# A change to a kernel

A Trainium2 kernel in raw Bass. Each change is traced through the code before it is run; then its result is given, and at the end why.

## The inputs

The reference program's inputs, by name, type and shape:

~~~text
x: float32 [16, 256, 512]
ctx_512: float32 [16, 256, 128]
L0_attn_Wq: float32 [3, 512, 512]
L0_attn_Wk: float32 [3, 512, 512]
L0_attn_Wv: float32 [3, 512, 512]
L0_attn_fc_w: float32 [512, 512]
L0_attn_fc_b: float32 [512]
L0_xattn_Wq: float32 [512, 512]
L0_xattn_Wkv_expand: float32 [1024, 128]
L0_xattn_Wout: float32 [512, 512]
L0_ffn_gate_w: float32 [64, 512]
L0_ffn_w_gate: float32 [64, 512, 352]
L0_ffn_w_up: float32 [64, 512, 352]
L0_ffn_w_down: float32 [64, 352, 512]
L0_ffn_sh_gate: float32 [704, 512]
L0_ffn_sh_up: float32 [704, 512]
L0_ffn_sh_down: float32 [512, 704]
~~~

## The kernel

This version passes the check below. Parts that the changes do not touch are left out, as marked.

~~~python
import math
from contextlib import ExitStack
import concourse.bass as bass
from concourse import mybir
F32 = mybir.dt.float32
F16 = mybir.dt.float16
U32 = mybir.dt.uint32
ALU = mybir.AluOpType
ACT = mybir.ActivationFunctionType
AX = mybir.AxisListType
P = 128
B, N, E = 16, 256, 512
T = B * N
H = 3
NH, HD, L = 16, 32, 128
NX, F, TOPK, CAP = 64, 352, 6, 128
FS = 2 * F
EC = E // P
NB = N // P
FC = 3
F_START = [0, P, F - P]
SC6 = 6
S_START = [0, P, 2 * P, 3 * P, 4 * P, FS - P]
EPS = 1e-5
W_SCALE = 64.0
SLOTS = NX * CAP
DUMMY = T
NO_SLOT = 16384.0
PASSES = [(0, 0), (0, 1), (1, 0)]
class Memory:
    def __init__(self, nc, stack):
        self.nc, self.stack = nc, stack
    def sb(self, name, shape, dt):
        return self.stack.enter_context(self.nc.sbuf_tensor(name, shape, dt))
    def ps(self, name, shape, dt):
        return self.stack.enter_context(self.nc.psum_tensor(name, shape, dt))
    def sem(self, name):
        return self.nc.alloc_semaphore(name)
def own_wait(eng, taken):
    eng.sem_inc(taken, 1)
def inverse_root(dve, link, out, variance, tmp):
    v, bits, t = tmp[:, 0], tmp[:, 1], tmp[:, 2]
    link(dve.tensor_scalar(v, variance, EPS, None, ALU.add))
    link(dve.tensor_scalar(bits.bitcast(U32), v.bitcast(U32), 1, None, ALU.logical_shift_right))
    link(dve.tensor_scalar(out.bitcast(U32), bits.bitcast(U32), -1.0, float(0x5F3759DF), ALU.mult, ALU.add))
    for _ in range(3):
        link(dve.tensor_tensor(t, out, out, ALU.mult))
        link(dve.scalar_tensor_tensor(t, t, -0.5, v, ALU.mult, ALU.mult))
        link(dve.scalar_tensor_tensor(out, t, 1.5, out, ALU.add, ALU.mult))
def build(nc, x, xT, ctxT, wq, wk, wv, fcT, fcb, xwqT, wkvT, woutT, gateT, w_gate, w_up, w_down,
          sgT, suT, sdT, out):
    x2_d = nc.dram_tensor("x2_rows", (T + CAP, E), F32).ap()
    x2T_d = nc.dram_tensor("x2_transposed", (T // P, P, 2 * EC * P), F16).ap()
    table_d = nc.dram_tensor("slot_table", (SLOTS, 2), U32).ap()
    moe_d = nc.dram_tensor("expert_sums", (T + CAP, E), F32).ap()
    with ExitStack() as outer:
# ... lines 57 to 64 left out
        with ExitStack() as s:
            mem = Memory(nc, s)
            w = dict(
                A=mem.sb("A_split", [P, 2, H, EC, E], F16),
                M=mem.sb("M_split", [P, 2, H, EC, E], F16),
# ... lines 70 to 93 left out
def prepare(nc, mem, ident, w, z_cols, wq, wk, wv, fcT, fcb, xwqT, wkvT, woutT, gateT):
    NSTAGE = 4
# ... lines 96 to 105 left out
    def rows(a):
        return a.rearrange("(c p) n -> p c n", p=P)
# ... lines 108 to 116 left out
    folds = [(kind, h, c) for h in range(H) for kind in ("M", "A") for c in range(EC)]
    def operands_split(kind, h):
        return 2 + 3 * h if kind == "M" else 4 + 3 * h
    staged = [mem.sem(f"staged{k}") for k in range(NSTAGE)]
    high = mem.sem("weight_high_half")
    low = mem.sem("weight_low_half")
    folded = mem.sem("folded")
    fold_high = mem.sem("fold_high_half")
    fold_low = mem.sem("fold_low_half")
    const = mem.sem("constants")
    bias_in = mem.sem("bias_loaded")
    def at(n):
        src, dst, cols = items[n]
        st = stage[:, n % NSTAGE, 0:cols]
        return st.rearrange("p (c n) -> p c n", c=src.shape[1]), dst
    with nc.Block() as block:
        @block.sync
        def _(sp):
            for n in range(len(items)):
                if n >= NSTAGE:
                    sp.wait_ge(low, n - NSTAGE + 1)
                sp.dma_start(at(n)[0], items[n][0]).then_inc(staged[n % NSTAGE], 16)
            sp.dma_start(w["bias"][:, :], fcb.rearrange("(a n) -> a n", a=1).broadcast_to([P, E]))\
              .then_inc(bias_in, 16)
            sp.wait_ge(bias_in, 16)
        @block.gpsimd
        def _(pool):
            step = mem.sem("pool_const_step")
            done = [0]
            def then_wait(ins):
                ins.then_inc(step, 1)
                done[0] += 1
                pool.wait_ge(step, done[0])
            then_wait(pool.memset(ident[:, :], 0.0))
            pool.affine_select(out=ident[:, :], in_=ident[:, :], compare_op=ALU.not_equal, fill=1.0,
                               base=0, pattern=[[-1, P]], channel_multiplier=1).then_inc(const, 1)
            pool.memset(w["zeros"][:, :], 0.0).then_inc(const, 1)
            then_wait(pool.memset(w["causal"][:, :], 0.0))
            pool.affine_select(out=w["causal"][:, P:N], in_=w["causal"][:, P:N], compare_op=ALU.is_ge,
                               fill=-1e30, base=0, pattern=[[-1, P]], channel_multiplier=1)\
                .then_inc(const, 1)
            then_wait(pool.memset(w["pick"][:, :, :], 0.0))
            for r in range(4):
                then_wait(pool.affine_select(
                    out=w["pick"][:, :, :], in_=w["pick"][:, :, :], compare_op=ALU.not_equal, fill=-1.0,
                    base=-32 * r, pattern=[[-1, EC], [0, P]], channel_multiplier=1))
            pool.memset(w["ones"][:, :], 1.0).then_inc(const, 1)
            then_wait(pool.memset(w["before"][:, :], 0.0))
            pool.affine_select(out=w["before"][:, :], in_=w["before"][:, :], compare_op=ALU.is_ge,
                               fill=1.0, base=0, pattern=[[-1, P]], channel_multiplier=1).then_inc(const, 1)
            pool.iota(w["iota"][:, :], pattern=[[1, NX]], base=0, channel_multiplier=0,
                      allow_small_or_imprecise_dtypes=True).then_inc(const, 1)
            pool.iota(w["first"][:, :], pattern=[[CAP, NX]], base=0, channel_multiplier=0,
                      allow_small_or_imprecise_dtypes=True).then_inc(const, 1)
            pool.iota(w["token"][:, :], pattern=[[P, NB]], base=0, channel_multiplier=1,
                      allow_small_or_imprecise_dtypes=True).then_inc(const, 1)
            then_wait(pool.iota(empty_id[:, :], pattern=[[0, NX]], base=DUMMY, channel_multiplier=1,
                                allow_small_or_imprecise_dtypes=True))
            then_wait(pool.memset(w["empty"][:, :, :].bitcast(F32), 0.0))
            pool.tensor_copy(w["empty"][:, :, 0], empty_id[:, :]).then_inc(const, 1)
            pool.wait_ge(const, 9)
        @block.scalar
        def _(act):
            def split(n):
                act.wait_ge(staged[n % NSTAGE], 16 * (n // NSTAGE + 1))
                src, dst = at(n)
                act.activation(dst(0), src, ACT.Copy, scale=W_SCALE).then_inc(high, 1)
            n = 0
            for j, (kind, h, c) in enumerate(folds):
                while n < min(len(items), operands_split(kind, h) + (c + 1) // 2):
                    split(n)
                    n += 1
                act.wait_ge(folded, j + 1)
                act.activation(w[kind][:, 0, h, c, :], bank[j % 4][:, :], ACT.Copy,
                               scale=1.0 / W_SCALE ** 2).then_inc(fold_high, 1)
            while n < len(items):
                split(n)
                n += 1
            act.wait_ge(high, len(items))
            act.wait_ge(fold_high, len(folds))
        @block.vector
        def _(dve):
            def split(n):
                dve.wait_ge(high, n + 1)
                src, dst = at(n)
                dve.scalar_tensor_tensor(dst(1), src, W_SCALE, dst(0), ALU.mult, ALU.subtract)\
                   .then_inc(low, 1)
            n = 0
            for j, (kind, h, c) in enumerate(folds):
                while n < min(len(items), operands_split(kind, h) + (c + 1) // 2):
                    split(n)
                    n += 1
                dve.wait_ge(fold_high, j + 1)
                dve.scalar_tensor_tensor(w[kind][:, 1, h, c, :], bank[j % 4][:, :], 1.0 / W_SCALE ** 2,
                                         w[kind][:, 0, h, c, :], ALU.mult, ALU.subtract)\
                   .then_inc(fold_low, 1)
            while n < len(items):
                split(n)
                n += 1
            dve.wait_ge(low, len(items))
            dve.wait_ge(fold_low, len(folds))
        @block.tensor
        def _(pe):
            for j, (kind, h, c) in enumerate(folds):
                pe.wait_ge(low, operands_split(kind, h))
                if j >= 4:
                    pe.wait_ge(fold_low, j - 3)
                left = (vs if kind == "M" else qs)
                right = fs if kind == "M" else ks
                k = 0
                for d in range(EC):
                    for a, b in PASSES:
                        moving = right[:, b, d, :] if kind == "M" else right[:, b, h, d, :]
                        last = pe.matmul(bank[j % 4][:, :], left[:, a, h, d, c * P:(c + 1) * P], moving,
                                         start=(k == 0), stop=(k == 3 * EC - 1))
                        k += 1
                last.then_inc(folded, 1)
BODY = [
    ("Y", 0, 0), ("TX", 0, 0), ("TX", 1, 0), ("Y", 0, 1), ("R", 0, 0), ("V", 0, 0), ("T", 0, 0),
    ("T", 1, 0), ("V", 0, 1), ("Q", 0, 0), ("Q", 1, 0), ("K", 0, 0), ("K", 1, 0), ("CT", 0, 0),
    ("RM", 0, 0), ("M", 0, 0), ("S", 0, 0), ("S", 0, 1), ("M", 1, 0), ("S1", 0, 0), ("RS", 0, 0),
    ("Y", 1, 0), ("M", 2, 0), ("S2", 0, 0), ("Y", 1, 1), ("M", 3, 0), ("V", 1, 0), ("MT", 0, 0),
    ("MT", 1, 0), ("S", 1, 0), ("S", 1, 1), ("S1", 1, 0), ("C", 0, 0), ("C", 1, 0), ("ST", 0, 0),
    ("V", 1, 1), ("S2", 1, 0), ("ST", 1, 0), ("P", 0, 0), ("Y", 2, 0), ("AV", 0, 0), ("ST", 2, 0),
    ("P", 1, 0), ("OM", 0, 0), ("Y", 2, 1), ("AV", 1, 0), ("ST", 3, 0), ("P", 2, 0), ("OM", 1, 0),
    ("V", 2, 0), ("AV", 2, 0), ("P", 3, 0), ("OM", 2, 0), ("V", 2, 1), ("AV", 3, 0), ("S", 2, 0),
    ("S", 2, 1), ("S1", 2, 0), ("OM", 3, 0), ("OUT", 0, 0), ("OUT", 1, 0), ("S2", 2, 0),
    ("LN2", 0, 0), ("O", 0, 0), ("O", 1, 0), ("LN1", 0, 0),
]
A_STEPS = {"Y", "V", "S", "S1", "S2", "O", "LN1"}
C_STEPS = {"TX", "R", "RM", "CT", "RS"}
RING_STEPS = {"Y", "V", "S", "O", "T", "Q", "K", "C", "MT", "AV", "OUT", "TX", "R", "CT"}
SPLIT_STEPS = {"Y", "V", "T", "Q", "K", "C", "TX"}
RING = 4
RING_A, RING_B, RING_C = 20, 16, 4
LINKS_A, LINKS_B, LINKS_C = 20, 18, 12
def done_before(i, per_a, per_b=0, per_c=0):
    if isinstance(i, int):
        return per_a * min(i, B) + per_b * min(max(i - 1, 0), B) + per_c * min(max(i - 2, 0), B)
    return i * (per_a + per_b + per_c) - (per_b + 2 * per_c)
def attend(nc, mem, ident, w, spare, x, xT, ctxT, x2_d, x2T_d, table_d, moe_d):
    x_in = mem.sb("x_in", [P, NB, E], F32)
    xT_in = mem.sb("xT_in", [P, EC, N], F32)
    c_in = mem.sb("ctx_in", [P, N], F32)
    xb = mem.sb("x_plus_bias", [P, NB, E], F32)
    xs = mem.sb("xT_split", [P, 2, EC, N], F16)
    cs = mem.sb("ctx_split", [P, 2, N], F16)
    e32 = mem.sb("exp_scores", [P, NB, N], F32)
    ws = mem.sb("weights_split", [P, 2, H, NB, N], F16)
    srow = mem.sb("score_rows", [P, NB, 4], F32)
    pre = mem.sb("pre_norm", [P, NB, E], F32)
    stats = mem.sb("stats", [P, NB, 6], F32)
    mv = mem.sb("mean_var", [P, NB, 2], F32)
    rstd = mem.sb("rstd", [P, NB], F32)
    root_tmp = mem.sb("root_tmp", [P, 3, NB], F32)
    x1 = mem.sb("x1", [P, NB, E], F32)
    x1s = mem.sb("x1T_split", [P, 2, EC, N], F16)
    q = mem.sb("q_split", [P, 2, EC, N], F16)
    k = mem.sb("k_split", [P, 2, EC, N], F16)
    cv = mem.sb("cv_split", [P, 2, NB, E], F16)
    mx = mem.sb("maxima", [P, NB, P], F32)
    mT = mem.sb("maxima_T", [P, N], F16)
    at_col = [0]
    def spare_cols(n):
        at_col[0] += n
        return spare[:, at_col[0] - n:at_col[0]]
    p32 = spare_cols(2 * 4 * (N + P)).rearrange("p (s r n) -> p s r n", s=2, r=4)
    ps = spare_cols(2 * 4 * (N + P)).bitcast(F16).rearrange("p (s a r n) -> p s a r n", s=2, a=2, r=4)
    v = spare_cols(H * NB * E).bitcast(F16).rearrange("p (a h t n) -> p a h t n", a=2, h=H, t=NB)
    os_ = spare_cols(EC * N).bitcast(F16).rearrange("p (a c n) -> p a c n", a=2, c=EC)
    x2s = spare_cols(NB * EC * P).bitcast(F16).rearrange("p (t a c n) -> p t a c n", t=NB, a=2, c=EC)
    hot = spare_cols(NB * TOPK * NX).rearrange("p (t k n) -> p t k n", t=NB, k=TOPK)
    hit = spare_cols(NB * TOPK * NX).rearrange("p (t k n) -> p t k n", t=NB, k=TOPK)
    y = spare_cols(EC * N).bitcast(F16).rearrange("p (a c n) -> p a c n", a=2, c=EC)
    pre2 = spare_cols(NB * E).rearrange("p (t n) -> p t n", t=NB)
    x2 = spare_cols(NB * E).rearrange("p (t n) -> p t n", t=NB)
    rden = mem.sb("inv_denominator", [P, N], F32)
    o32 = mem.sb("cross_out", [P, 2, N], F32)
    lg = mem.sb("logits", [P, NB, NX], F32)
    ex = mem.sb("exp_logits", [P, NB, NX], F32)
    top = mem.sb("top8", [P, NB, 8], F32)
    topi = mem.sb("top8_index", [P, NB, 8], U32)
    topf = mem.sb("top8_index_float", [P, NB, 8], F32)
    etop = mem.sb("exp_top8", [P, NB, 8], F32)
    rrow = mem.sb("router_rows", [P, NB, 4], F32)
    chosen = mem.sb("chosen", [P, NB, NX], F16)
    total = mem.sb("chosen_before", [P, NX], F16)
    over = mem.sb("over_capacity", [P, NB, NX], F32)
    slot = mem.sb("slots", [P, NB, NX], F32)
    slotk = mem.sb("slot_of_choice", [P, NB, TOPK], F32)
    sloti = mem.sb("slot_of_choice_int", [P, NB, TOPK], U32)
    rec = mem.sb("table_records", [P, NB, TOPK, 2], U32)
    bank = [mem.ps(f"ring{n}", [P, 512], F32) for n in range(RING)]
    quad = mem.ps("quad", [P, 4, 512], F32)
    xT_loaded, ctx_loaded, x_loaded = mem.sem("xT_loaded"), mem.sem("ctx_loaded"), mem.sem("x_loaded")
    xT_split, ctx_split_, xb_ready = mem.sem("xT_split_done"), mem.sem("ctx_split_done"), mem.sem("xb_ready")
    full = mem.sem("ring_full")
    high = mem.sem("ring_high_half")
    free = mem.sem("ring_free")
    smax = mem.sem("score_max")
    sexp = mem.sem("score_exp")
    whigh = mem.sem("attention_weight_high")
    wready = mem.sem("attention_weights_ready")
    ln1, ln2 = mem.sem("x1_ready"), mem.sem("x2_ready")
    quad_full = mem.sem("quad_full")
    quad_max = mem.sem("quad_max")
    pexp = mem.sem("quad_exp")
    pmask = mem.sem("causal_masked")
    phigh = mem.sem("p_high_half")
    pready = mem.sem("p_ready")
    ohigh = mem.sem("cross_out_high")
    oready = mem.sem("cross_out_ready")
    x2_stored, x2T_stored = mem.sem("x2_stored"), mem.sem("x2T_stored")
    filled, slots_empty = mem.sem("dram_filled"), mem.sem("slots_empty")
    rmax, rexp = mem.sem("router_max"), mem.sem("router_exp")
    chosen_ready = mem.sem("chosen_ready")
    rec_ready = mem.sem("records_ready")
    scattered = mem.sem("records_scattered")
    rec_used = mem.sem("records_used")
    dve_step = mem.sem("dve_step")
    xfer = mem.sem("pool_high_half")
    taken = mem.sem("waits_taken")
    FULL = lambda steps: {s: n for n, s in enumerate(x for x in steps if x[0] in RING_STEPS)}
    SPLIT = lambda steps: {s: n for n, s in enumerate(x for x in steps if x[0] in SPLIT_STEPS)}
    class Body:
        def __init__(self, i):
            self.i = i
            self.a = not (isinstance(i, int) and i >= B)
            self.b = not (isinstance(i, int) and not 1 <= i <= B)
            self.c = not (isinstance(i, int) and i < 2)
            self.steps = [s for s in BODY if
                          (self.a if s[0] in A_STEPS else self.c if s[0] in C_STEPS else self.b)]
            self.ring, self.split = FULL(self.steps), SPLIT(self.steps)
        def is_(self, i):
            return isinstance(self.i, int) and self.i == i
        def job(self, *step):
            return done_before(self.i, RING_A, RING_B, RING_C) + (self.ring[step] + 1)
        def last_job(self, *step):
            steps = [s for s in BODY if s in FULL(BODY) and (s[0] in A_STEPS or not self.is_(1))]
            after = len(steps) - 1 - steps.index(step)
            return done_before(self.i, RING_A, RING_B, RING_C) - after
        def high(self, *step):
            return done_before(self.i, 12, 8, 2) + (self.split[step] + 1)
        def n(self, per_a, per_b, per_c, extra):
            return done_before(self.i, per_a, per_b, per_c) + extra
        def bank(self, *step):
            return bank[self.ring[step] % RING]
        def reuse(self, eng, *step):
            j = self.ring[step]
            if not (self.is_(0) and j < RING):
                eng.wait_ge(free, done_before(self.i, RING_A, RING_B, RING_C) + (j - RING + 1))
    def bodies(eng, emit):
        emit(Body(0))
        emit(Body(1))
        with eng.Fori(2, B) as i:
            emit(Body(i))
        emit(Body(B))
        emit(Body(B + 1))
    x_d = x.rearrange("(t p) e -> p t e", p=P)
    xT_d = xT.rearrange("(c p) t -> p c t", p=P)
    with nc.Block() as block:
        @block.sync
        def _(sp):
            def fills():
                sp.dma_start(table_d.rearrange("(e p) c -> p e c", p=CAP), w["empty"][:, :, :])\
                  .then_inc(slots_empty, 16)
                n = 0
                for r in range(0, T, 2 * P):
                    sp.dma_start(moe_d[r:r + 2 * P, :].rearrange("(p r) n -> p (r n)", r=2), w["zeros"][:, :])\
                      .then_inc(filled, 16)
                    n += 1
                for d in (moe_d, x2_d):
                    sp.dma_start(d[T:T + CAP, :], w["zeros"][:, 0:E]).then_inc(filled, 16)
                    n += 1
                return n
            filling = [0]
            def emit(b):
                i = b.i
                if b.a:
                    if not b.is_(0):
                        sp.wait_ge(xT_split, b.n(1, 0, 0, 0))
                    sp.dma_start(xT_in[:, :, :], xT_d[:, :, bass.ds(i * N, N)]).then_inc(xT_loaded, 16)
                if b.b:
                    if not b.is_(1):
                        sp.wait_ge(ctx_split_, b.n(0, 1, 0, 0))
                    sp.dma_start(c_in[:, :], ctxT[:, bass.ds((i - 1) * N, N)]).then_inc(ctx_loaded, 16)
                if b.a:
                    if not b.is_(0):
                        sp.wait_ge(xb_ready, b.n(1, 0, 0, 0))
                    sp.dma_start(x_in[:, :, :], x_d[:, bass.ds(i * NB, NB), :]).then_inc(x_loaded, 16)
                if b.c:
                    sp.wait_ge(ln2, b.n(0, 0, 1, 1))
                    sp.dma_start(x2_d[bass.ds((i - 2) * N, N), :].rearrange("(t p) e -> p t e", p=P),
                                 x2[:, :, :]).then_inc(x2_stored, 16)
                    sp.wait_ge(free, b.job("TX", 1, 0))
                    sp.dma_start(x2T_d[bass.ds((i - 2) * NB, NB), :, :].rearrange("t p n -> p t n"),
                                 x2s[:, :, :, :, :].rearrange("p t a c n -> p t (a c n)"))\
                      .then_inc(x2T_stored, 16)
                if b.is_(0):
                    filling[0] = fills()
            sp.sem_inc(x2T_stored, 1)
            bodies(sp, emit)
            sp.wait_ge(x2_stored, 16 * B)
            sp.wait_ge(x2T_stored, 16 * B + 1)
            sp.wait_ge(filled, 16 * filling[0])
        @block.gpsimd
        def _(pool):
            def emit(b):
                if b.a:
                    pool.wait_ge(xT_loaded, b.n(16, 0, 0, 16))
                    if not b.is_(0):
                        pool.wait_ge(full, b.last_job("S", H - 1, 1))
                    own_wait(pool, taken)
                    pool.tensor_copy(xs[:, 0, :, :], xT_in[:, :, :]).then_inc(xfer, 1)
                    pool.wait_ge(xfer, b.n(1, 1, 0, 1))
                    pool.tensor_tensor(xs[:, 1, :, :], xT_in[:, :, :], xs[:, 0, :, :], ALU.subtract)\
                        .then_inc(xT_split, 1)
                if b.b:
                    pool.wait_ge(ctx_loaded, b.n(0, 16, 0, 16))
                    if not b.is_(1):
                        pool.wait_ge(full, b.last_job("C", 1, 0))
                    own_wait(pool, taken)
                    pool.tensor_copy(cs[:, 0, :], c_in[:, :]).then_inc(xfer, 1)
                    pool.wait_ge(xfer, b.n(1, 1, 0, 2 if b.a else 1))
                    pool.tensor_tensor(cs[:, 1, :], c_in[:, :], cs[:, 0, :], ALU.subtract)\
                        .then_inc(ctx_split_, 1)
                if b.a:
                    pool.wait_ge(x_loaded, b.n(16, 0, 0, 16))
                    if not b.is_(0):
                        pool.wait_ge(ln1, b.n(1, 0, 0, 0))
                    for t in range(NB):
                        last = pool.tensor_tensor(xb[:, t, :], x_in[:, t, :], w["bias"][:, :], ALU.add)
                    last.then_inc(xb_ready, 1)
                if b.c:
                    pool.wait_ge(rec_ready, b.n(0, 0, 1, 1))
                    own_wait(pool, taken)
                    for tb in range(NB):
                        for c in range(TOPK):
                            pool.indirect_dma_start(
                                table_d, bass.IndirectOffsetOnAxis(ap=sloti[:, tb, c:c + 1], axis=0),
                                rec[:, tb, c, :], None, bounds_check=SLOTS - 1, oob_is_err=False)\
                                .then_inc(scattered, 16)
                if b.b:
                    for g in range(EC):
                        pool.wait_ge(pexp, b.n(0, 4, 0, g + 1))
                        own_wait(pool, taken)
                        pool.affine_select(
                            out=p32[:, g % 2, :, 0:2 * P], in_=p32[:, g % 2, :, 0:2 * P],
                            compare_op=ALU.is_ge, fill=0.0, base=0, pattern=[[0, 4], [0, 2], [1, P]],
                            channel_multiplier=-1).then_inc(pmask, 1)
                if b.is_(0):
                    pool.wait_ge(slots_empty, 16)
                    pool.sem_inc(rec_used, 1)
                if b.c:
                    pool.wait_ge(scattered, 16 * NB * TOPK * b.n(0, 0, 1, 1))
                    pool.sem_inc(rec_used, 1)
            bodies(pool, emit)
            pool.wait_ge(scattered, 16 * NB * TOPK * B)
        @block.tensor
        def _(pe):
            def product(out_, left, right, chunks, inc=None):
                n = 0
                for c in range(chunks):
                    for a, b in PASSES:
                        last = pe.matmul(out_, left(a, c), right(b, c), start=(n == 0),
                                         stop=(n == 3 * chunks - 1))
                        n += 1
                return last
            def emit(b):
                for s in b.steps:
                    name, g, h = s
                    if s in b.ring:
                        b.reuse(pe, *s)
                        o = b.bank(*s)
                    if name == "Y":
                        if h == 0 and g == 0:
                            pe.wait_ge(xT_split, b.n(1, 0, 0, 1))
                        for l in range(2):
                            f = 2 * h + l
                            last = product(o[:, l * N:(l + 1) * N],
                                           lambda a, c: w["A"][:, a, g, c, f * P:(f + 1) * P],
                                           lambda a, c: xs[:, a, c, :], EC)
                    elif name == "V":
                        last = product(o[:, :], lambda a, c: xs[:, a, c, h * P:(h + 1) * P],
                                       lambda a, c: w["M"][:, a, g, c, :], EC)
                    elif name == "S":
                        pe.wait_ge(free, b.job("Y", g, 1))
                        last = product(o[:, 0:N], lambda a, c: xs[:, a, c, h * P:(h + 1) * P],
                                       lambda a, c: y[:, a, c, :], EC)
                    elif name == "O":
                        pe.wait_ge(free, b.job("V", H - 1, 1))
                        pe.wait_ge(wready, b.n(H, 0, 0, H))
                        last = product(o[:, :],
                                       lambda a, c: ws[:, a, c // NB, c % NB, g * P:(g + 1) * P],
                                       lambda a, c: v[:, a, c // NB, c % NB, :], H * NB)
                    elif name in ("T", "TX"):
                        src = x1 if name == "T" else x2
                        pe.wait_ge(ln1 if name == "T" else ln2, b.n(0, 1, 0, 1) if name == "T" else b.n(0, 0, 1, 1))
                        for l in range(2):
                            for t in range(NB):
                                last = pe.transpose(o[:, (l * NB + t) * P:(l * NB + t + 1) * P],
                                                    src[:, t, (2 * g + l) * P:(2 * g + l + 1) * P],
                                                    ident[:, :])
                    elif name == "Q":
                        pe.wait_ge(free, b.job("T", 1, 0))
                        for l in range(2):
                            d = 2 * g + l
                            last = product(o[:, l * N:(l + 1) * N],
                                           lambda a, c: w["xwq"][:, a, c, d * P:(d + 1) * P],
                                           lambda a, c: x1s[:, a, c, :], EC)
                    elif name == "K":
                        if g == 0:
                            pe.wait_ge(ctx_split_, b.n(0, 1, 0, 1))
                        for l in range(2):
                            d = 2 * g + l
                            last = product(o[:, l * N:(l + 1) * N],
                                           lambda a, c: w["wkv"][:, a, d * P:(d + 1) * P],
                                           lambda a, c: cs[:, a, :], 1)
                    elif name == "C":
                        last = product(o[:, :], lambda a, c: cs[:, a, g * P:(g + 1) * P],
                                       lambda a, c: w["wkv"][:, a, E:2 * E], 1)
                    elif name == "M":
                        if g == 0:
                            pe.wait_ge(free, b.job("K", 1, 0))
                            if not b.is_(1):
                                pe.wait_ge(pexp, b.n(0, 4, 0, 0))
                        else:
                            pe.wait_ge(quad_max, b.n(0, 4, 0, g))
                        for lo, hi, q0 in ((0, P, 0), (P, P + N, P)):
                            for r in range(4):
                                rows = slice(32 * r, 32 * r + 32)
                                last = pe.matmul(quad[:, r, lo:hi], q[rows, 0, g, q0:q0 + P],
                                                 k[rows, 0, g, 0:hi - lo], start=True, stop=True)
                        last.then_inc(quad_full, 1)
                    elif name == "MT":
                        pe.wait_ge(quad_max, b.n(0, 4, 0, 4))
                        last = pe.transpose(o[:, 0:P], mx[:, g, :], ident[:, :])
                    elif name == "ST":
                        if g == 0:
                            pe.wait_ge(free, b.job("MT", 1, 0))
                        else:
                            pe.wait_ge(pexp, b.n(0, 4, 0, g))
# ... lines 559 to 568 left out
                        last.then_inc(quad_full, 1)
                    elif name == "AV":
                        pe.wait_ge(pready, b.n(0, 4, 0, g + 1))
                        if g == 0:
# ... lines 573 to 584 left out
                        for kb, q0, lo in ((0, 0, P), (1, P, 0)):
                            for c in range(2):
# ... lines 587 to 592 left out
                                n += 1
                    elif name == "OUT":
                        pe.wait_ge(oready, b.n(0, 4, 0, 4))
                        last = product(o[:, :], lambda a, c: os_[:, a, c, g * P:(g + 1) * P],
# ... lines 597 to 610 left out
                    if s in b.ring:
                        last.then_inc(full, 1)
            bodies(pe, emit)
        def halves(name, g, h, o):
# ... lines 615 to 629 left out
        SC = 1.0 / math.sqrt(E)
        @block.scalar
        def _(act):
            def emit(b):
                for s in b.steps:
                    name, g, h = s
                    if s in b.split:
                        act.wait_ge(full, b.job(*s))
                        if name == "TX" and g == 0:
                            act.wait_ge(x2T_stored, b.n(0, 0, 16, 1))
                        src, half, scale = halves(name, g, h, b.bank(*s))
                        act.activation(half(0), src, ACT.Copy, scale=scale).then_inc(high, 1)
                    elif name == "S":
# ... lines 643 to 645 left out
                        act.activation(e32[:, h, :], b.bank(*s)[:, 0:N], ACT.Exp, scale=SC,
                                       bias=srow[:, h, 1:2], accum_out=srow[:, h, 2:3]).then_inc(sexp, 1)
                    elif name == "S1":
                        for t in range(NB):
                            act.wait_ge(free, b.job("S", g, t))
                            act.activation(ws[:, 0, g, t, :], e32[:, t, :], ACT.Copy,
                                           scale=srow[:, t, 3:4]).then_inc(whigh, 1)
                    elif name == "ST":
                        act.wait_ge(quad_full, b.n(0, 8, 0, 4 + g + 1))
                        if not (b.is_(1) and g < 2):
                            act.wait_ge(pready, b.n(0, 4, 0, g - 1))
                        act.activation(p32[:, g % 2, :, :], quad[:, :, 0:N + P], ACT.Exp).then_inc(pexp, 1)
                    elif name == "P":
                        act.wait_ge(pmask, b.n(0, 4, 0, g + 1))
                        if g >= 2:
                            act.wait_ge(full, b.job("AV", g - 2, 0))
                        act.activation(ps[:, g % 2, 0, :, :], p32[:, g % 2, :, :], ACT.Copy).then_inc(phigh, 1)
                    elif name == "OM":
                        act.wait_ge(free, b.job("AV", g, 0))
                        act.activation(os_[:, 0, g, :], o32[:, g % 2, :], ACT.Copy).then_inc(ohigh, 1)
                    elif name == "RM":
                        act.wait_ge(rmax, b.n(0, 0, 1, 1))
                        for t in range(NB):
# ... lines 669 to 674 left out
        def _(dve):
# ... lines 676 to 679 left out
            def emit(b):
                links[0] = 0
                def link(ins):
                    ins.then_inc(dve_step, 1)
                    links[0] += 1
                    dve.wait_ge(dve_step, done_before(b.i, LINKS_A, LINKS_B, LINKS_C) + (1 + links[0]))
# ... lines 686 to 698 left out
                for s in b.steps:
# ... lines 700 to 712 left out
                    elif name == "S":
                        dve.wait_ge(full, b.job(*s))
                        link(dve.reduce_max(srow[:, h, 0:1], o[:, 0:N], axis=AX.X))
                        dve.tensor_scalar(srow[:, h, 1:2], srow[:, h, 0:1], -SC, None, ALU.mult)\
                           .then_inc(smax, 1)
                    elif name == "S1":
                        for t in range(NB):
                            dve.wait_ge(sexp, b.n(2 * H, 0, 0, 2 * g + t + 1))
                            dve.reciprocal(srow[:, t, 3:4], srow[:, t, 2:3]).then_inc(free, 1)
                    elif name == "S2":
                        dve.wait_ge(whigh, b.n(2 * H, 0, 0, 2 * g + 2))
                        for t in range(NB):
# ... lines 725 to 727 left out
                    elif name == "O":
                        dve.wait_ge(full, b.job(*s))
                        if g == 0:
                            dve.wait_ge(xb_ready, b.n(1, 0, 0, 1))
# ... lines 732 to 736 left out
                    elif name == "M":
# ... lines 738 to 745 left out
                        last.then_inc(quad_max, 1)
                    elif name == "MT":
                        dve.wait_ge(full, b.job(*s))
                        dve.tensor_copy(mT[:, g * P:(g + 1) * P], o[:, 0:P]).then_inc(free, 1)
                    elif name == "P":
                        dve.wait_ge(phigh, b.n(0, 4, 0, g + 1))
                        dve.tensor_tensor(ps[:, g % 2, 1, :, :], p32[:, g % 2, :, :], ps[:, g % 2, 0, :, :],
                                          ALU.subtract).then_inc(pready, 1)
                    elif name == "AV":
                        dve.wait_ge(full, b.job(*s))
                        link(dve.reciprocal(rden[:, :], o[:, N:2 * N]))
                        dve.tensor_tensor(o32[:, g % 2, :], o[:, 0:N], rden[:, :], ALU.mult)\
                           .then_inc(free, 1)
                    elif name == "OM":
                        dve.wait_ge(ohigh, b.n(0, 4, 0, g + 1))
                        dve.tensor_tensor(os_[:, 1, g, :], o32[:, g % 2, :], os_[:, 0, g, :], ALU.subtract)\
                           .then_inc(oready, 1)
                    elif name == "OUT":
                        dve.wait_ge(full, b.job(*s))
                        dve.scalar_tensor_tensor(pre2[:, g, :], o[:, :], 1.0 / W_SCALE, x1[:, g, :],
                                                 ALU.mult, ALU.add).then_inc(free, 1)
                    elif name == "LN2":
                        dve.wait_ge(free, b.job("OUT", 1, 0))
                        if not b.is_(1):
                            dve.wait_ge(x2_stored, b.n(0, 16, 0, 0))
                        norm(pre2, x2, ln2)
                    elif name == "R":
                        dve.wait_ge(full, b.job(*s))
                        dve.tensor_copy(lg[:, :, :], o[:, 0:NB * NX].rearrange("p (t n) -> p t n", t=NB))\
                           .then_inc(free, 1)
# ... lines 776 to 796 left out
                        last.then_inc(chosen_ready, 1)
                    elif name == "RM":
                        dve.wait_ge(rec_used, b.n(0, 0, 1, 1))
                        dve.wait_ge(rexp, b.n(0, 0, 2 * NB, 2 * NB))
# ... lines 801 to 807 left out
                    elif name == "CT":
                        dve.wait_ge(full, b.job(*s))
                        count = o[:, 0:NB * NX].rearrange("p (t n) -> p t n", t=NB)
                        dve.tensor_scalar(over[:, :, :], count, float(CAP), NO_SLOT, ALU.is_ge, ALU.mult)
# ... lines 812 to 815 left out
                        link(dve.tensor_tensor(total[:, :], total[:, :], chosen[:, 1, :], ALU.add))
                    elif name == "RS":
                        dve.wait_ge(free, b.job("CT", 0, 0))
                        link(dve.tensor_tensor(slot[:, :, :], slot[:, :, :], over[:, :, :], ALU.add))
# ... lines 820 to 828 left out
MOE = [
# ... lines 830 to 833 left out
MOE_JOBS = {s: n for n, s in enumerate(x for x in MOE if not x[0].startswith("W"))}
MOE_BANK = [n % 8 for n in range(16)] + [3]
MOE_SPLITS = [s for s in MOE if s[0] in ("X", "HT", "SHT")]
MOE_GATES = [s for s in MOE if s[0] in ("G", "SG")]
MOE_UPS = [s for s in MOE if s[0] in ("U", "SU")]
MOE_WEIGHTS = [s for s in MOE if s[0].startswith("W")]
def experts(nc, mem, ident, z, w_gate, w_up, w_down, x2_d, x2T_d, table_d, moe_d, shared_stage,
            sgT, suT, sdT):
    BODIES = T // P
    NJ = len(MOE_JOBS)
    HALF = FS // 2
    assert NX == 2 * BODIES and HALF <= 512 and len(MOE_BANK) == NJ
    shared = dict(SG=mem.sb("shared_gate", [P, 2, EC, FS], F16), SU=mem.sb("shared_up", [P, 2, EC, FS], F16),
                  SD=mem.sb("shared_down", [P, 2, SC6, E], F16))
    wf = dict(WG=mem.sb("gate_in", [P, 2, EC * F], F32), WU=mem.sb("up_in", [P, 2, EC * F], F32),
              WD=mem.sb("down_in", [P, 2, FC * E], F32))
    wh = dict(WG=mem.sb("w_gate_split", [P, 2, 2, EC * F], F16), WU=mem.sb("w_up_split", [P, 2, 2, EC * F], F16),
              WD=mem.sb("w_down_split", [P, 2, 2, FC * E], F16))
# ... lines 852 to 875 left out
    gathered = [mem.sem(f"gathered{s}") for s in range(2)]
    full, high, free = mem.sem("moe_full"), mem.sem("moe_high"), mem.sem("moe_free")
    silu = mem.sem("silu_ready")
    prod = mem.sem("hidden_ready")
    added = mem.sem("expert_added")
    taken = mem.sem("waits_taken_3")
    def count(order, i, step):
        return i * len(order) + (order.index(step) + 1)
    def job(i, *step):
        return i * NJ + (MOE_JOBS[step] + 1)
    def bank_of(step):
        return banks[MOE_BANK[MOE_JOBS[step]]]
    def reuse(eng, i, step, first):
        j = MOE_JOBS[step]
        earlier = [n for n in range(j) if MOE_BANK[n] == MOE_BANK[j]]
        if earlier:
            eng.wait_ge(free, i * NJ + (earlier[-1] + 1))
        elif not first:
            before = max(n for n in range(NJ) if MOE_BANK[n] == MOE_BANK[j])
            eng.wait_ge(free, i * NJ + (before + 1 - NJ))
    def bodies(eng, emit):
        emit(0, True)
        with eng.Fori(1, BODIES) as i:
            emit(i, False)
    with nc.Block() as block:
        @block.sync
        def _(sp):
            sp.dma_start(records[:, :, :], table_d.rearrange("(e p) c -> p e c", p=CAP)).then_inc(records_in, 16)
            def emit(i, first):
# ... lines 905 to 908 left out
                for s in range(2):
# ... lines 910 to 922 left out
                    if s == 0:
                        if not first:
                            sp.wait_ge(full, job(i - 1, "SU", 1))
                        sp.dma_start(x2t[:, :, :, :].rearrange("p a c n -> p (a c n)"),
                                     x2T_d[bass.ds(i, 1), :, :].rearrange("o p n -> p (o n)")).then_inc(x2t_in, 16)
# ... lines 928 to 943 left out
        def _(pool):
            def gather(i, first):
                for s in range(2):
                    if not first:
                        pool.wait_ge(gathered[s], 16 * i)
                        pool.wait_ge(full, job(i - 1, "X", s))
                        own_wait(pool, taken)
                    pool.tensor_copy(gi[:, s, :], records[:, bass.ds(2 * i + s, 1), 0]).then_inc(index_ready, 1)
                    pool.wait_ge(index_ready, (4 * i - 2 if not first else 0) + (s + 1))
                    own_wait(pool, taken)
                    pool.indirect_dma_start(xg[:, s, :], None, x2_d,
                                            bass.IndirectOffsetOnAxis(ap=gi[:, s, :], axis=0),
                                            bounds_check=T + CAP - 1).then_inc(gathered[s], 16)
            def add(i, first, gathers_after):
                for s in range(2):
                    pool.wait_ge(free, job(i, "D", s))
                    if not (first and s == 0):
                        pool.wait_ge(added, 32 * i + 16 * s)
                    own_wait(pool, taken)
                    pool.tensor_copy(si[:, s, :], records[:, bass.ds(2 * i + s, 1), 0]).then_inc(index_ready, 1)
                    pool.wait_ge(index_ready, 4 * i + (2 + gathers_after + s + 1))
                    own_wait(pool, taken)
                    pool.indirect_dma_start(moe_d, bass.IndirectOffsetOnAxis(ap=si[:, s, :], axis=0),
                                            d32[:, s, :], None, bounds_check=T + CAP - 1,
                                            compute_op=ALU.add).then_inc(added, 16)
# ... lines 969 to 978 left out
        def _(pe):
            def product(out_, left, right, chunks):
                n = 0
                for c in range(chunks):
                    for a, b in PASSES:
                        last = pe.matmul(out_, left(a, c), right(b, c), start=(n == 0),
                                         stop=(n == 3 * chunks - 1))
                        n += 1
                return last
            def emit(i, first):
                for step in MOE:
# ... lines 990 to 1028 left out
                    elif name == "SD":
# ... lines 1030 to 1032 left out
                        last = product(o[:, :], lambda a, f: shs[:, a, f, :],
                                       lambda b, f: shared["SD"][:, b, f, :], SC6)
                    last.then_inc(full, 1)
            bodies(pe, emit)
        def halves(step):
            name, s = step
            if name == "X":
                return EC * P, lambda a: xgs[:, s, a, :, :].rearrange("p c n -> p (c n)")
            if name == "HT":
                return FC * P, lambda a: hs[:, s, a, :, :].rearrange("p f n -> p (f n)")
            return FC * P, lambda a: shs[:, a, FC * s:FC * (s + 1), :].rearrange("p f n -> p (f n)")
        def silu_of(name, s):
            return silu32[:, s, :] if name in ("G", "U") else ssilu32[:, s * HALF:(s + 1) * HALF]
        @block.scalar
        def _(act):
            def split_shared(name):
                act.activation(shared[name][:, 0, :, :].rearrange("p c n -> p (c n)"),
                               shared_stage[name], ACT.Copy, scale=W_SCALE).then_inc(shared_high, 1)
            act.wait_ge(sg_in, 16)
            split_shared("SG")
            def emit(i, first):
                for step in MOE:
# ... lines 1055 to 1062 left out
                    if step in MOE_SPLITS:
                        act.wait_ge(full, job(i, *step))
                        cols, half = halves(step)
                        act.activation(half(0), bank_of(step)[:, 0:cols], ACT.Copy).then_inc(high, 1)
                    elif name in wf:
                        act.wait_ge(w_in[name, s], (16 * i + 16) * (2 if name == "WD" else 1))
                        if not first:
                            act.wait_ge(full, job(i - 1, name[1], s))
                        act.activation(wh[name][:, s, 0, :], wf[name][:, s, :], ACT.Copy, scale=W_SCALE)\
                           .then_inc(w_high, 1)
                    elif step in MOE_GATES:
                        act.wait_ge(full, job(i, *step))
                        if not first:
                            act.wait_ge(prod, count(MOE_UPS, i - 1, ("U" if name == "G" else "SU", s)))
# ... lines 1077 to 1080 left out
        def _(dve):
# ... lines 1082 to 1085 left out
            def split_shared(n, name):
                dve.wait_ge(shared_high, n + 1)
                dve.scalar_tensor_tensor(shared[name][:, 1, :, :].rearrange("p c n -> p (c n)"),
                                         shared_stage[name], W_SCALE,
                                         shared[name][:, 0, :, :].rearrange("p c n -> p (c n)"),
                                         ALU.mult, ALU.subtract).then_inc(shared_low, 1)
            split_shared(0, "SG")
            dve.wait_ge(records_in, 16)
            def emit(i, first):
                for step in MOE:
# ... lines 1096 to 1111 left out
                    elif step in MOE_UPS:
                        dve.wait_ge(full, job(i, *step))
                        dve.wait_ge(silu, count(MOE_GATES, i, ("G" if name == "U" else "SG", s)))
                        dst = h32[:, s, :] if name == "U" else sh32[:, s * HALF:(s + 1) * HALF]
# ... lines 1116 to 1120 left out
                    elif name == "D":
                        dve.wait_ge(full, job(i, *step))
                        if not first:
                            dve.wait_ge(added, 32 * i + (16 * s - 16))
# ... lines 1125 to 1127 left out
                    elif name == "SD":
                        dve.wait_ge(full, job(i, *step))
                        dve.wait_ge(x2n_in, 16 * i + 16)
                        dve.scalar_tensor_tensor(z[:, bass.ds(i, 1), :].rearrange("p o n -> p (o n)"),
# ... lines 1132 to 1134 left out
def finish(nc, mem, moe_d, z, out):
    R = 4
    TILES = T // (P * R)
# ... lines 1138 to 1148 left out
    def rows(d, n):
        return d[n * P * R:(n + 1) * P * R, :].rearrange("(r p) n -> p r n", r=R)
    with nc.Block() as block:
        @block.sync
        def _(sp):
            for n in range(TILES):
                if n >= 2:
                    sp.wait_ge(summed, n - 1)
                sp.dma_start(a[:, n % 2], rows(moe_d, n)).then_inc(loaded[n % 2], 16)
# ... lines 1158 to 1160 left out
            def link(ins):
                ins.then_inc(step, 1)
                links[0] += 1
                dve.wait_ge(step, links[0])
# ... lines 1165 to 1196 left out
def kernel(x, ctx_512, L0_attn_Wq, L0_attn_Wk, L0_attn_Wv, L0_attn_fc_w, L0_attn_fc_b, L0_xattn_Wq,
# ... lines 1198 to 1202 left out
    def rows(a):
        return np.ascontiguousarray(a)
# ... lines 1205 to 1216 left out
    args = [nc.dram_tensor(f"in_{k}", a.shape, mybir.dt.from_np(a.dtype), kind="ExternalInput").ap()
            for k, a in arrays.items()]
    out = nc.dram_tensor("out_rows_dram", (T, E), F32, kind="ExternalOutput").ap()
# ... lines 1220 to 1223 left out
~~~

## The check

Each version is built for the chip and then run in the instruction-level simulator with its race detector on. The run must end, and the outputs must be finite and agree with the reference within bounds. A version can fail by a data race, a semaphore race, a deadlock, NaN or inf, wrong values, a read of memory that it has not written, or a refusal by the build. The simulator fills memory that was never written with NaN and refuses most reads of bytes that still belong to an earlier tile.

## Change 1, to the kernel above

~~~diff
--- before.py
+++ after.py
@@ -234,13 +234,13 @@
 BODY = [
     ("Y", 0, 0), ("TX", 0, 0), ("TX", 1, 0), ("Y", 0, 1), ("R", 0, 0), ("V", 0, 0), ("T", 0, 0),
     ("T", 1, 0), ("V", 0, 1), ("Q", 0, 0), ("Q", 1, 0), ("K", 0, 0), ("K", 1, 0), ("CT", 0, 0),
-    ("RM", 0, 0), ("M", 0, 0), ("S", 0, 0), ("S", 0, 1), ("M", 1, 0), ("S1", 0, 0), ("RS", 0, 0),
-    ("Y", 1, 0), ("M", 2, 0), ("S2", 0, 0), ("Y", 1, 1), ("M", 3, 0), ("V", 1, 0), ("MT", 0, 0),
-    ("MT", 1, 0), ("S", 1, 0), ("S", 1, 1), ("S1", 1, 0), ("C", 0, 0), ("C", 1, 0), ("ST", 0, 0),
-    ("V", 1, 1), ("S2", 1, 0), ("ST", 1, 0), ("P", 0, 0), ("Y", 2, 0), ("AV", 0, 0), ("ST", 2, 0),
-    ("P", 1, 0), ("OM", 0, 0), ("Y", 2, 1), ("AV", 1, 0), ("ST", 3, 0), ("P", 2, 0), ("OM", 1, 0),
-    ("V", 2, 0), ("AV", 2, 0), ("P", 3, 0), ("OM", 2, 0), ("V", 2, 1), ("AV", 3, 0), ("S", 2, 0),
-    ("S", 2, 1), ("S1", 2, 0), ("OM", 3, 0), ("OUT", 0, 0), ("OUT", 1, 0), ("S2", 2, 0),
+    ("C", 0, 0), ("C", 1, 0), ("RM", 0, 0), ("S", 0, 0), ("S", 0, 1), ("M", 0, 0), ("S1", 0, 0),
+    ("Y", 1, 0), ("M", 1, 0), ("Y", 1, 1), ("M", 2, 0), ("V", 1, 0), ("M", 3, 0), ("V", 1, 1),
+    ("MT", 0, 0), ("MT", 1, 0), ("S2", 0, 0), ("S", 1, 0), ("S", 1, 1), ("RS", 0, 0), ("ST", 0, 0),
+    ("S1", 1, 0), ("Y", 2, 0), ("ST", 1, 0), ("P", 0, 0), ("S2", 1, 0), ("Y", 2, 1), ("ST", 2, 0),
+    ("AV", 0, 0), ("P", 1, 0), ("V", 2, 0), ("ST", 3, 0), ("OM", 0, 0), ("AV", 1, 0), ("P", 2, 0),
+    ("OM", 1, 0), ("S", 2, 0), ("S", 2, 1), ("S1", 2, 0), ("AV", 2, 0), ("P", 3, 0), ("OM", 2, 0),
+    ("AV", 3, 0), ("V", 2, 1), ("OM", 3, 0), ("OUT", 0, 0), ("OUT", 1, 0), ("S2", 2, 0),
     ("LN2", 0, 0), ("O", 0, 0), ("O", 1, 0), ("LN1", 0, 0),
 ]
 A_STEPS = {"Y", "V", "S", "S1", "S2", "O", "LN1"}
~~~

### Trace

1. The diff has one hunk, in `BODY`. `("C", ...)` moves up to just before `("RM", 0, 0)`. `("M", 0, 0)` moves behind `S(0,*)`, and M, MT and S2 are re-spaced. `("RS", 0, 0)` moves behind `S(1,1)`. ST, P, AV and OM are re-interleaved with Y(2) and V(2). `("S", 2, *)` moves ahead of `AV(2)`, `AV(3)` and `("V", 2, 1)`. Touched through the order, among others: ring banks and job numbers (`full`, `free`, `high`), `quad`, `xs`, `y`, `v`, `e32`, `srow`, `ws`, `cs`, `cv`, `p32`, `ps`, `o32`. No shapes or constants change. Parts of `halves` and several emit branches are left out, so the verdict rests on the printed lines.

2. Are the step counts intact? Ring steps: Y 6, V 6, S 6, O 2 make 20 for A; T 2, Q 2, K 2, C 2, MT 2, AV 4, OUT 2 make 16 for B; TX 2, R and CT make 4 for C. These match `RING_A, RING_B, RING_C = 20, 16, 4`. Each is a multiple of 4, so `self.ring[step] % RING` agrees with the running job count. Splits are 12, 8 and 2, as in `high()`. Closed.

3. Does `free` rise in ring order? The S banks are freed only in S1 (`dve.reciprocal(...).then_inc(free, 1)`, two increments). Between `S(0,1)` and `S1(0)` stands only `M(0)`; between `S(1,1)` and `S1(1)` stand RS and ST; between `S(2,1)` and `S1(2)` nothing. None of these is a ring step, so no later job's increment overtakes an S job's.

4. Does moving C break `cs` or `cv`? Pool rewrites `cs` after `pool.wait_ge(full, b.last_job("C", 1, 0))`. K, the other reader of `cs`, still precedes C on the tensor queue. `last_job` counts 40-step `BODY` entries even where the previous body has no C-class steps (i = 2). That is right only if no TX, R or CT follows the named step. CT precedes C, so this holds. `cv` is rewritten after a `full` that follows the previous body's AV. The Trainium skill's TensorE page states that matmuls start and complete in program order. Closed.

5. Quad and softmax chain. M(g) from g = 1 on waits `quad_max` g, and the vector queue meets M in order 0, 1, 2, 3, before MT. ST(0) follows MT(1). On the scalar queue the order is ST0, ST1, P0, ST2, P1, ST3. ST2 needs `pready` 1, from P0; ST3 needs 2, from P1; both come earlier. P2 needs the `full` of AV0 and P3 that of AV1; both are earlier in the list. `o32[g % 2]`: OM(0) precedes AV(2), and OM(1) precedes AV(3). There is no cycle here.

6. RS is later; can Pool block the masks? Pool waits `rec_ready` before its `affine_select` loop. RS precedes `P(0)` on the vector queue, and what precedes RS there (S, V, MT, S2 and others) needs no `pmask` of the same body. No deadlock arises.

7. Attention scratch. `srow`, `e32`: S2(0) precedes S(1,0), and S2(1) precedes S(2,0). `y`: Y(1,0) is issued after S(0,1) and Y(2,0) after S(1,1), so the `full` awaited before a split covers the old readers. `v`: O waits `free` of `b.job("V", H - 1, 1)`, which is still earlier than O.

8. `xs` remains. Writer, on Pool at the start of the next body:
`pool.wait_ge(xT_loaded, b.n(16, 0, 0, 16))`
`pool.wait_ge(full, b.last_job("S", H - 1, 1))`
`pool.tensor_copy(xs[:, 0, :, :], xT_in[:, :, :])`.
Readers are Y, V and S. The wait names S(2,1) as the last reader. Is it? In the old list `("V", 2, 1)` stood before `("S", 2, 0)`; now it stands after `("AV", 3, 0)`, behind both S(2) steps. V reads `xs[:, a, c, h * P:(h + 1) * P]`, here columns 128 to 255, both halves.

9. Numbers for body 1's wait. Body 0 has only A ring steps, in the order Y00, Y01, V00, V01, S00, S01, Y10, Y11, V10, V11, S10, S11, Y20, Y21, V20, S20, S21, V21, O0, O1. `is_(1)` keeps only A steps in `last_job`: index of S21 is 16, `after` = 19 - 16 = 3, `done_before(1)` = 20, so the wait is `full` >= 17. V21 is job 18. The wait passes when S21 ends, before V21's 12 matmuls have read `xs`.

10. A middle trip. In the full list, after S(2,1) come AV2, AV3, V21, OUT0, OUT1, O0, O1: `after` = 7. For i = 2, `done_before` = 20*2 + 16*1 = 56, so the wait is 49, while V21 is job 56 - 4 = 52. For every loop body it is likewise three jobs short. Body B has no A part, so the last `xs` overwrite is in body B - 1, with the same gap.

11. Can another wait order Pool behind V21? `xT_loaded` is raised by a load gated only on `xT_split` of the previous body (the reads of `xT_in`). In body 0 Pool's other waits are `x_loaded` and `slots_empty`, neither tied to V21. In later bodies its last waits before this one include `pexp` of ST(3), which precedes V21, and scatter completions. `ln1` is awaited only later, before `xb`. In the other direction, V21 on PE has no wait on Pool beyond the body's first `xT_split`. So nothing orders Pool's write of `xs` with PE's read. The Trainium skill's architecture page says engines run in parallel and synchronize only through semaphores, so this is an unordered write against a read.

12. Weighing: the ring, quad and softmax orders close, with no cycle found. The missing order on `xs` occurs at the body 0 to body 1 boundary and at each later one, on any schedule, since the wait value itself is short by at least one job. Mixed V values could follow, but the race detector should meet the unordered accesses first. The forecast is a data race on `xs` between Pool's `tensor_copy` (and the following subtract) and the matmuls of `("V", 2, 1)`.

Verdict before the run: it fails with a data race (chance of passing: 3 in 100).

### Result

The version failed with a data race.

~~~text
RaceCondition: Single-core race (core 0)
WRITE(xT_split) without proper synchronization with prior op READ(xT_split) which is PE instruction #566, but this WRITE is only synchronized with PE instructions through #564.
Prior Instruction I-1267 :  PE Matmult out=[dt.float32@ring1_set:[[512, 128], [1, 512]]] in=[dt.float16@M_split_set+10240:[[12288, 128], [1, 512]], dt.float16@xT_split_set+128:[[2048, 128], [1, 128]]] start_tensor_calc=False stop_tensor_calc=False tile_size=(128, 128) tile_position=(0, 0) 
Current Instruction I-743 :  PL TensorCopy out=[dt.float16@xT_split_set:[[2048, 128], [1, 1024]]] in=[dt.float32@xT_in_set:[[1024, 128], [1, 1024]]]  update:S[pool_high_half]++1
~~~

## Trying a fix

Steps 8 to 11 found it: `ring1` with `M_split_set+10240` and `xT_split_set+128` is the second pass of `("V", 2, 1)`, PE #566. Pool's `TensorCopy` into `xT_split` is synchronized only through #564. The wait must name V(2,1), now the last `xs` reader.

~~~diff
--- before.py
+++ after.py
@@ -426,5 +426,5 @@
                     pool.wait_ge(xT_loaded, b.n(16, 0, 0, 16))
                     if not b.is_(0):
-                        pool.wait_ge(full, b.last_job("S", H - 1, 1))
+                        pool.wait_ge(full, b.last_job("V", H - 1, 1))
                     own_wait(pool, taken)
                     pool.tensor_copy(xs[:, 0, :, :], xT_in[:, :, :]).then_inc(xfer, 1)
~~~

Body 1 now waits for `full` 18 and body 2 for 52, V(2,1)'s own jobs. All Y, V and S readers of `xs` are then finished. V(2,1) needs nothing from Pool's next body, so the later wait should close no cycle, and no count or buffer changes. The remaining risk is a second ordering fault hidden by this first one, mainly in left-out branches; the other printed waits recount correctly. Chance of passing: 93 in 100.

The patched version passed the check.

The run confirms that waiting for V(2,1) cures the fault with the whole new order kept; the patched version was not run on a chip. "The wait must name V(2,1)" is too strong: a later job of the same body, such as O(0,0), would cover it too. "No count ... changes" overlooks the awaited `full` values, 17 to 18 and 49 to 52. The printed code shows no second place to mend.

## Why change 1 failed

The rule, from the Trainium skill's architecture page, is that engines are ordered only by semaphores, so the wait before an overwrite has to cover the last reader in the new order. Before the change V(2,1) preceded S(2,1) on the tensor queue. Matmuls complete in program order, so the `full` of S(2,1) covered both readers.

A chip would be exposed too: Pool may overwrite `xs` with the next batch before V(2,1) has loaded all of it as its stationary operand, giving wrong V values (not run).

The trace in hindsight. Steps 8 to 10 decided it: the moved V(2,1), the wait of 17 against job 18, and 49 against 52 all recount correctly.

Step 11 has three slips. "Pool's other waits are `x_loaded` and `slots_empty`" omits body 0's `pool.wait_ge(xfer, ...)`, which Pool's own copy satisfies. "no wait on Pool beyond the body's first `xT_split`" is false from body 1 on: K waits `ctx_split_` on PE before V(2,1). "a load gated only on `xT_split`" holds for body 1's load; from body 2 on the load also stands behind the previous body's waits in the sync queue, such as `xb_ready`. None of these orders the later overwrite behind V(2,1).

The trace named no second fault. The patched version keeps the new order and passes, so the run bears out steps 3 to 7 in closing their doubts, and `halves` and the other omitted branches hid no fault that the check found.

To carry over. When a step list is reordered, find for each buffer the last step in the new order that reads it, and check that the waits ahead of the overwrite, directly or through a chain, cover that step; a wait tied by name to one step goes short when another reader moves behind it, unless another wait covers that reader.
